# A change to a kernel

A Trainium2 kernel in raw Bass. Each change is traced through the code before it is run; then its result is given, and at the end why.

## The inputs

The reference program's inputs, by name, type and shape:

~~~text
x: float32 [12500, 128]
src: int32 [400000]
dst: int32 [400000]
edge_attr_64: float32 [400000, 64]
L0_gnn_node_W1: float32 [128, 64]
L0_gnn_node_b1: float32 [64]
L0_gnn_node_W2: float32 [64, 64]
L0_gnn_node_b2: float32 [64]
L0_gnn_edge_W1: float32 [64, 64]
L0_gnn_edge_b1: float32 [64]
L0_gnn_edge_W2: float32 [64, 64]
L0_gnn_edge_b2: float32 [64]
L0_gnn_msg_W1: float32 [192, 64]
L0_gnn_msg_b1: float32 [64]
L0_gnn_msg_W2: float32 [64, 64]
L0_gnn_msg_b2: float32 [64]
L0_gnn_upd_W1: float32 [192, 64]
L0_gnn_upd_b1: float32 [64]
L0_gnn_upd_W2: float32 [64, 128]
L0_gnn_upd_b2: float32 [128]
L0_gnn_ln_g: float32 [128]
L0_gnn_ln_b: float32 [128]
~~~

## The kernel

This version passes the check below. Parts that the changes do not touch are left out, as marked.

~~~python
import numpy as np
import concourse.bass as bass
import concourse.mybir as mybir
from contextlib import ExitStack
F32, I32, U8 = mybir.dt.float32, mybir.dt.int32, mybir.dt.uint8
ALU, ACT, AX = mybir.AluOpType, mybir.ActivationFunctionType, mybir.AxisListType
ds = bass.ds
P = 128
H = 64
D = 128
W = 64
TILES = 5
UE = TILES * P
HALF = UE // 2
ROUND = 25
# ... lines 16 to 22 stand in the diff
GN = 500
GJ = 4
GP = GN // GJ
NB = 512
EPS = 1e-5
SPECIAL = [1, 3, 5, 7, 9, 11, 13, 15, 17, 19, 21, 23]
COLS = dict(vector=53, scalar=75)
COLBUF = 4
LEADIN = 4
HALF_AT = 13
LIST_AT = (21, 8)
# ... lines 34 to 41 stand in the diff
        program(nc, a, out, stack)
def program(nc, a, out, stack):
    def sb(name, shape, dt):
        return stack.enter_context(nc.sbuf_tensor(name, shape, dt))
    def ps(name, shape, dt=F32):
        return stack.enter_context(nc.psum_tensor(name, shape, dt))
    def sem(name):
        return stack.enter_context(nc.semaphore(name))
    N = a["x"].shape[0]
    E = a["edgeT"].shape[1]
    UNITS = E // UE
    GROUPS = N // GN
    ROUNDS = UNITS // ROUND
    WINDOWS = -(-N // W)
    NPAD = N + W
    assert UNITS * UE == E and ROUNDS * ROUND == UNITS and GROUPS * GN == N and ROUNDS == GROUPS
    assert sum(CHUNKS) == ROUND and LEAD + max(AT.values()) < ROUND
    PAIRS = -(-N // (2 * NB))
    whole = N // (2 * NB)
    left = N - whole * 2 * NB
    assert PAIRS == whole + 1 and 0 < left <= NB and left % GJ == 0
# ... lines 63 to 65 left out
    byte_list = {who: nc.dram_tensor("bytes_for_" + who, (LISTED * LOAD[who],), I32, kind="Internal").ap() for who in COLS}
    assert all(LISTED >= UNITS + LEADIN + ROUND and LISTED * LOAD[who] % P == 0 for who in COLS)
    agg = sb("agg", [P, NPAD], F32)
    dst = sb("dst", [P, E // P], I32)
# ... lines 70 to 72 left out
    src = sb("src", [P, E // P], I32)
    win_start = sb("win_start", [1, UNITS], I32)
    flags = sb("flags", [1, 2], I32)
    iota = sb("iota", [P, W], F32)
    iota_p = sb("iota_p", [P, 1], F32)
    w_e1 = sb("w_e1", [P, P], F32)
# ... lines 79 to 88 left out
    ones = sb("ones", [P, P], F32)
    w_ab = sb("w_ab", [P, 2 * H], F32)
    b_ab = sb("b_ab", [P, 2, H], F32)
    w_ux = sb("w_ux", [D, H], F32)
    of_count = sb("of_count", [H + 1, H], F32)
    w_ug = sb("w_ug", [H + 1, H], F32)
    b_u1 = sb("b_u1", [H, 1], F32)
    w_u2 = sb("w_u2", [H + 1, D], F32)
    ln_g = sb("ln_g", [P, D], F32)
    ln_b = sb("ln_b", [P, D], F32)
    e_ring = sb("e_ring", [P, sum(CHUNKS[:2]), HALF], F32)
# ... lines 100 to 113 stand in the diff
    SR = 3
# ... lines 115 to 120 stand in the diff
    must = rows[:, 2 * UNITS:2 * UNITS + LEAD + ROUNDS * ROUND]
    spread = sb("spread", [P, 2], F32)
    bad = sb("bad", [P, 3], F32)
    behind = sb("behind", [1, 2], F32)
    dst_raw = sb("dst_raw", [P, TILES], I32)
    src_raw = sb("src_raw", [P, TILES], I32)
    dst_f = sb("dst_f", [P, TILES], F32)
    a_rows = work[:, 0:TILES * H].rearrange("p (k n) -> p k n", n=H)
    iota_k = sb("iota_k", [P, W], F32)
    def piece_of_work(k, rows, shape=None):
        t = work[0:rows, k * BANK:(k + 1) * BANK]
# ... lines 132 to 134 left out
    mean = piece_of_work(3, H + 1)
# ... lines 136 to 138 left out
    stats = sb("stats", [GP, GJ, 6], F32)
    mv = sb("mv", [GP, GJ, 2], F32)
    rstd = sb("rstd", [GP, GJ], F32)
    var = sb("var", [GP, GJ], F32)
    half = sb("half", [GP, GJ], F32)
    bits = sb("bits", [GP, GJ], I32)
    p_hid = ps("p_hid", [P, 2, BANK])
    p_pre = ps("p_pre", [P, 2, BANK])
    p_sum = ps("p_sum", [P, 2, BANK])
# ... lines 148 to 151 left out
    p_iota, p_row = p_const[:, 0:W], p_const[H:P, W:W + 1]
    p_ab = [p_pre[:, :, :], p_sum[:, :, :]]
    p_w, p_a, p_u, p_flag = p_last[:, 0:2 * H], p_last[:, 2 * H:3 * H], p_last[0:H + 1, 3 * H:5 * H], p_last[0:1, 400:401]
    spans = [(k, min(BANK, UNITS - k), bank) for k, bank in zip(range(0, UNITS, BANK), (p_const, p_last))]
    assert spans[-1][0] + spans[-1][1] == UNITS
    CUT = BANK // 4
    pieces = [(k + at, min(CUT, c - at), at, bank) for k, c, bank in spans for at in range(0, c, CUT)]
# ... lines 159 to 175 left out
    s_sta = [sem(f"a_stored{i}") for i in range(SR)]
    s_stb = [sem(f"b_stored{i}") for i in range(SR)]
# ... lines 178 to 185 left out
    e_in = [sem(f"e_in{i}") for i in range(2)]
    d_in = [sem(f"dst_row_in{i}") for i in range(2)]
    a_in = [sem(f"a_in{i}") for i in range(RING)]
    b_in = [sem(f"b_in{i}") for i in range(BRING)]
    list_in = [sem(f"column_list_in{i}") for i in range(2)]
    lead_in = sem("first_columns_in")
    s_cols = sem("column_nodes_in")
    s_byte = sem("column_bytes")
    s_stl = sem("column_bytes_stored")
    s_nt = sem("nodes_kept")
    col_ok = dict(vector=sem("columns_by_vector"), scalar=sem("columns_by_scalar"))
    second_mm = sem("second_mm")
# ... lines 198 to 203 stand in the diff
    sum_ok = sem("sum_ok")
    marks = {str(e.engine): sem(f"mark{n}") for n, e in enumerate((nc.sync, nc.gpsimd, nc.tensor, nc.scalar, nc.vector))}
    gen = {n: sem("gen_" + n) for n in ("in", "b", "hid_mm", "hid", "pre_mm", "pre", "msg", "hot", "sum", "done", "v")}
    bias_loads = [(vecs[:, 0:1], a["node_b2"].unsqueeze(1)), (vecs[:, 1:2], a["edge_b2"].unsqueeze(1)),
                  (b_m1[:, :], a["msg_b1"].unsqueeze(0))]
    first_fold = [(n2T[:, :], a["node_W2T"]), (wm1[:, :, :], a["msg_W1"].rearrange("(w k) n -> k w n", k=H))]
    fold_loads = [(e2T[:, :], a["edge_W2T"]), (m2T[:, :], a["msg_W2T"]), (u1g[:, :], a["upd_W1"][D:D + H, :]),
                  (vecs[:, 2:3], a["msg_b2"].unsqueeze(1))]
    def by(who, units):
        return COLS[who] * len(SPECIAL) * units // ROUND
    assert sum(COLS.values()) == P and len(SPECIAL) % COLBUF == 0
    assert all(by(who, k + 1) - by(who, k) <= LOAD[who] for who in COLS for k in range(ROUND))
    EARLY = BLAG
    FIRST = EARLY * TILES
    later_loads = [
        (w_e1[0:H, 0:H], a["edge_W1"]), (w_e1[H:P, H:P], a["edge_W1"]),
        (b_e1[0:H, :], a["edge_b1"].unsqueeze(1)), (b_e1[H:P, :], a["edge_b1"].unsqueeze(1)),
        (w_ux[:, :], a["upd_W1"][0:D, :]), (b_u1[:, :], a["upd_b1"].unsqueeze(1)),
        (w_u2[0:H, :], a["upd_W2"]), (w_u2[H:H + 1, :], a["upd_b2"].unsqueeze(0)),
# ... lines 223 to 235 left out
    def stores(k, which):
        return len([n for n in range(k) if n % SR == which])
    def table_rows(table, k):
        first, gs, n = pair_of[k]
        return table[first:first + gs * n, :].rearrange("(g p j) n -> p g (j n)", g=gs, j=GJ)
    def staged(k, which):
        _, gs, n = pair_of[k]
        return to_ab[0:n // GJ, k % SR, which, 0:gs * GJ, :].rearrange("p (g j) n -> p g (j n)", j=GJ)
    def sync_nodes(eng):
        LAG = 3
        eng.dma_start(w_n1[:, :], a["node_W1"]).then_inc(s_wx, 16)
        for k in range(PAIRS + LAG):
            if k < PAIRS:
                first, gs, n = pair_of[k]
                if k >= XR:
                    eng.wait_ge(s_h, k - XR + 1)
                eng.dma_start(xT[k % XR][:, 0:gs * n], a["xT"][:, first:first + gs * n]).then_inc(s_x[k % XR], 16)
            if k == 0:
                for rows in (slice(0, H), slice(H, P)):
                    eng.dma_start(b_n1[rows, :], a["node_b1"].unsqueeze(1)).then_inc(s_bx, 16)
# ... lines 256 to 260 left out
            if k >= LAG:
                g = k - LAG
                eng.wait_ge(s_abc, g + 1)
                eng.dma_start(table_rows(b_table, g), staged(g, 1)).then_inc(s_stb[g % SR], 16)
        eng.dma_start(src[:, FIRST:], a["src"][:, FIRST:]).then_inc(s_src, 16)
        store_column_bytes(eng)
    def a_table_stored(eng):
        for i in range(SR):
            eng.wait_ge(s_sta[i], 16 * stores(PAIRS, i))
        eng.wait_ge(s_pad, 16)
    def pool_nodes(eng):
        eng.iota(iota[:, :], [[1, W]], base=0, channel_multiplier=0,
                 allow_small_or_imprecise_dtypes=True).then_inc(s_pool, 1)
        eng.iota(iota_p[:, :], [[0, 1]], base=-H, channel_multiplier=1,
# ... lines 275 to 281 left out
        for k in range(PAIRS):
            eng.wait_ge(s_abc, k + 1)
            eng.dma_start(table_rows(a_table, k), staged(k, 0)).then_inc(s_sta[k % SR], 16)
        for i in range(SR):
            eng.wait_ge(s_stb[i], 16 * stores(PAIRS, i))
    def scalar_nodes(eng):
# ... lines 288 to 290 left out
        for k in range(PAIRS):
            if k < PAIRS:
                _, gs, n = pair_of[k]
                eng.wait_ge(s_h, k + 1)
                if k >= SR:
                    eng.wait_ge(s_ab, k - SR + 1)
# ... lines 297 to 299 left out
                first, _, _ = pair_of[k]
# ... lines 301 to 307 left out
            if k == 5:
                eng.dma_start(dst[:, :], a["dst"]).then_inc(s_dst, 16)
            if k == PAIRS - 2:
                for who, words in column_parts():
                    eng.dma_start(words, a["cols_" + who]).then_inc(s_cols, 16)
        for to, of in later_loads:
            eng.dma_start(to, of).then_inc(s_w2, 16)
    def tensor_nodes(eng):
# ... lines 316 to 325 left out
        def node_tables(k):
# ... lines 327 to 330 left out
            rows = n // GJ
# ... lines 332 to 344 left out
        for k, part in enumerate((0, 0, 1)):
# ... lines 346 to 366 left out
        eng.wait_ge(s_abc, PAIRS)
# ... lines 368 to 370 left out
    def vector_nodes(eng):
# ... lines 372 to 377 left out
        eng.memset(w_e1[H:P, 0:H], 0.0).then_inc(s_const, 1)
        eng.memset(msg[:, :, :, H:H + 1], 1.0).then_inc(s_const, 1)
# ... lines 380 to 382 left out
        def late_fold():
            eng.wait_ge(s_fold, 2)
            eng.tensor_copy(w_ug[:, :], p_u[:, 0:H]).then_inc(s_fcopy, 1)
            eng.tensor_copy(wa_ring[0:H, :, :], p_u[0:H, H:2 * H].unsqueeze(1).to_broadcast([H, RING, H])).then_inc(s_fcopy, 1)
        def window_starts():
            eng.wait_ge(s_dst, 16)
            first = dst[0:1, :].rearrange("p (u t) -> p u t", t=TILES)[:, :, 0]
            eng.tensor_copy(win_start[:, :], first).then_inc(s_v, 1)
            eng.tensor_copy(startf[:, :], first).then_inc(s_sf, 1)
        def column_bytes():
            eng.wait_ge(s_cols, 16 * len(COLS))
# ... lines 394 to 398 left out
        def constants():
# ... lines 400 to 404 left out
            eng.tensor_copy(p_row, iota_p[H:P, :]).then_inc(s_const, 1)
        def local_dst(piece):
            at0, c, at, bank = pieces[piece]
            def step():
                def view(t):
                    return t.rearrange("p (u t) -> p u t", t=TILES)
                eng.wait_ge(s_v, 1)
                eng.wait_ge(s_sf, 1)
                eng.tensor_tensor(view(local(at0 * TILES, (at0 + c) * TILES)), view(dst[:, at0 * TILES:(at0 + c) * TILES]),
                                  bank[:, at:at + c].unsqueeze(2).to_broadcast([P, c, TILES]),
                                  ALU.subtract).then_inc(s_local, 1)
            return step
        def schedule():
            eng.wait_ge(s_pool, 4)
            eng.wait_ge(s_v, 3)
            eng.tensor_tensor(ahead[:, :], startf[:, :], must[:, 0:UNITS], ALU.subtract).then_inc(s_v, 1)
# ... lines 421 to 424 left out
        def marks_of_bad():
# ... lines 426 to 429 left out
            eng.tensor_tensor(bad[:, 2:3], bad[:, 0:1], bad[:, 1:2], ALU.add).then_inc(s_v, 1)
        def piece_end(which, op, piece):
            at0, c, _, _ = pieces[piece]
            def step():
                eng.wait_ge(s_local, piece + 1)
                eng.tensor_reduce(ends[:, which, piece:piece + 1], local(at0 * TILES, (at0 + c) * TILES), AX.X, op)\
                   .then_inc(s_ends, 1)
# ... lines 437 to 441 left out
        steps = [local_dst(n) for n in range(len(pieces))]
# ... lines 443 to 445 left out
        for k in range(PAIRS):
# ... lines 447 to 451 left out
            if k >= SR:
                eng.wait_ge(s_sta[s], 16 * stores(k, s))
                eng.wait_ge(s_stb[s], 16 * stores(k, s))
            rows, parts = n // GJ, gs * GJ
            eng.tensor_tensor(to_ab[0:rows, s, :, 0:parts, :].rearrange("p t q n -> p q t n"),
                              p_ab[k % 2][0:rows, 0:gs, :].rearrange("p g (j t n) -> p (g j) t n", j=GJ, t=2),
                              b_ab[0:rows, :, :].unsqueeze(1).to_broadcast([rows, parts, 2, H]), ALU.add).then_inc(s_abc, 1)
            for step in beside.get(k, []):
                step()
        for step in [column_bytes] + steps[2:] + [both_ends, schedule, marks_of_bad, constants]:
# ... lines 462 to 465 left out
        eng.tensor_tensor(flags[:, 1:2], p_flag, behind[:, 1:2], ALU.add).then_inc(s_flag, 1)
    def wait_alone(eng, s, value):
        eng.wait_ge(s, value)
        if not isinstance(value, int):
            eng.sem_inc(marks[str(eng.engine)], 1)
    def window_starts_of(eng, u, n=WORDS):
        _, starts = nc.values_load_multi_w_load_instructions(
            win_start[0:1, ds(u, n)], engines=[eng.engine], min_val=0, max_val=N - 1,
# ... lines 474 to 476 left out
    def next_start(eng, r, i):
        if not isinstance(r, int):
            return window_starts_of(eng, r * ROUND + i, 1)[0]
        u = r * ROUND + i
        if u % WORDS == 0:
            loaded[str(eng.engine)] = window_starts_of(eng, u, min(WORDS, UNITS - u))
        return loaded[str(eng.engine)][u % WORDS]
    def chunk_of(i):
        c = next(c for c in range(len(CHUNKS)) if i < sum(CHUNKS[:c + 1]))
        return c, i - sum(CHUNKS[:c])
    def spot(i):
        c, at = chunk_of(i)
        return SLOT_AT[c % 2] + at
    def chunk_value(r, c, each):
        return each * ((len(CHUNKS) // 2) * r + c // 2 + 1)
    def b_slot(i):
        return i % BLAG if i < ROUND - 1 else BLAG
    def gathered(i):
        return [k for k in range(TILES) if not (i in SPECIAL and k == TILES - 1)]
    def b_value(r, i):
        each = [16 * len(gathered(j)) for j in range(ROUND) if b_slot(j) == b_slot(i)]
        so_far = [16 * len(gathered(j)) for j in range(i + 1) if b_slot(j) == b_slot(i)]
        return sum(each) * r + sum(so_far)
    def cols_value(who, r, i):
        k = SPECIAL.index(i)
        chunks = next(c for c in range(i + LEADIN) if by(who, c) >= COLS[who] * (k + 1))
        return r * ROUND + chunks
    def part_of(who, chunk, part, parts):
        first, last = by(who, chunk), by(who, chunk + 1)
        cut = first + (-(-(last - first) // (2 * WORDS)) * WORDS if parts == 2 else last - first)
        return (first, cut) if part == 0 else (cut, last)
    def loaded_columns(eng, who, chunk, part=0, parts=1):
        first, last = part_of(who, chunk, part, parts)
        at, n = first - by(who, chunk), -(-(last - first) // WORDS) * WORDS
        _, starts = nc.values_load_multi_w_load_instructions(
            lists[who][:, chunk, at:at + n], engines=[eng.engine], min_val=0, max_val=4 * (N - 1),
            skip_runtime_bounds_check_because="an edge's source is a node")
        return starts
    def copied_columns(eng, who, copy, chunk, starts, part=0, parts=1):
        first, last = part_of(who, chunk, part, parts)
        of = [nT_bytes[:, ds(start, 4)] for start in starts[0:last - first]]
        for j in range(last - first):
            if j % 6 == 0:
                for ap in of[j:j + 6]:
                    eng.lower_ap(ap)
            special, at = divmod(first + j, COLS[who])
            at += COLS["vector"] if who == "scalar" else 0
            end = copy(colbuf[:, special % COLBUF, at:at + 1].bitcast(U8), of[j])
        return end
    def column_parts():
        at = 0
        for who in COLS:
            words = LISTED * LOAD[who] // P
            yield who, all_cols[:, at:at + words]
            at += words
    def store_column_bytes(eng):
        eng.wait_ge(s_byte, 1)
        for who, words in column_parts():
# ... lines 535 to 548 stand in the diff
                steps[at](eng, GROUPS - 1, None)
        with eng.Else():
# ... lines 551 to 557 stand in the diff
                general(eng)
            with eng.Fori(0, GROUPS) as g:
# ... lines 560 to 578 stand in the diff
        return eng.activation(msg[:, i % 2, :, 0:H], of, ACT.Silu)
# ... lines 580 to 586 stand in the diff
        for who in COLS:
            eng.dma_start(lists[who][:, at:at + n, :].rearrange("o k n -> o (k n)"),
# ... lines 589 to 605 stand in the diff
        eng.wait_ge(lead_in, 32)
        eng.wait_ge(s_nt, PAIRS)
        for chunk in range(LEADIN):
            starts_a = loaded_columns(eng, "scalar", chunk, 0, 2)
# ... lines 610 to 617 stand in the diff
                first = r * (ROUND * UE) + i * UE
                here = slice(spot(i), spot(i) + n)
                wait_alone(eng, second_mm, r * ROUND + i + LEAD - CHUNKS[c - 1])
                cols = a["edgeT"][:, ds(first, n * UE)].rearrange("k (u c) -> k u c", c=UE)
                for part in range(2):
                    eng.dma_start(e_ring[part * H:(part + 1) * H, here, :], cols[:, :, part * HALF:(part + 1) * HALF])\
                       .then_inc(e_in[c % 2], 16)
                eng.dma_start(dst_ring[:, here, :].rearrange("p u c -> p (u c)"),
                              a["dst_row"][ds(first, n * UE)].partition_broadcast(H)).then_inc(d_in[c % 2], 16)
            start = next_start(eng, r, i)
            wait_alone(eng, second_mm, r * ROUND + i + 1)
            eng.dma_start(wa_ring[H:P, i % RING, :], a_table[ds(start, W), :]).then_inc(a_in[i % RING], 16)
            if i in LIST_AT:
                half = LIST_AT.index(i)
                copied = r * ROUND + LEADIN + (HALF_AT if half == 0 else 0)
                chunk, n = ((r + 1) * ROUND, HALF_AT) if half == 0 else (r * ROUND + HALF_AT, ROUND - HALF_AT)
# ... lines 634 to 641 stand in the diff
            if u >= BLAG:
                wait_alone(eng, pre_mm, u - BLAG + 1)
            for k in gathered(i):
# ... lines 645 to 733 stand in the diff
        eng.dma_start(u_xT[:, :], a["xT"][:, ds(g * GN, GN)]).then_inc(s_ux, 16)
        eng.dma_start(u_x[:, :, :], a["x"][ds(g * GN, GN), :].rearrange("(p j) n -> p j n", j=GJ)).then_inc(s_ux, 16)
    def up_store(eng, g, u):
        wait_alone(eng, s_uo, g + 1)
        eng.dma_start(out[ds(g * GN, GN), :].rearrange("(p j) n -> p j n", j=GJ), o[:, :, :]).then_inc(s_out, 16)
    def up_stored(eng, g, u):
# ... lines 740 to 746 stand in the diff
        eng.matmul(p_inv, of_count[:, :], agg[0:H + 1, ds(g * GN, GN)], start=True, stop=True).then_inc(s_un, 1)
    def up_layer1(eng, g, u):
        wait_alone(eng, s_ux, g * 32 + 32)
        wait_alone(eng, s_um, g + 1)
        eng.matmul(p_up, w_ux[:, :], u_xT[:, :], start=True, stop=False)
        eng.matmul(p_up, w_ug[:, :], mean[:, :], start=False, stop=True).then_inc(s_uu, 1)
    def up_layer2(eng, g, u):
        wait_alone(eng, s_uh, g + 1)
        for j in range(GJ):
            last = eng.matmul(p_down[:, j * D:(j + 1) * D], u_hid[:, j:GN:GJ], w_u2[:, :], start=True, stop=True)
        last.then_inc(s_ud, 1)
# ... lines 758 to 767 left out
    def up_mean(eng, g, u):
        cols = ds(g * GN, GN)
# ... lines 770 to 772 left out
        eng.tensor_scalar(mean[H:H + 1, :], agg[H:H + 1, cols], 1.0, None, ALU.min)
        eng.tensor_tensor(mean[0:H, :], agg[0:H, cols], p_inv, ALU.mult).then_inc(s_um, 1)
    def moments(eng, g, k):
        for j in range(GJ):
            last = eng.bn_stats(stats[:, j, :], y[:, j, :])
        link(eng, g, k, last)
        for j in range(GJ):
            last = eng.bn_aggr(mv[:, j, :], stats[:, j, :])
        link(eng, g, k + 1, last)
        link(eng, g, k + 2, eng.tensor_scalar(var[:, :], mv[:, :, 1], EPS, None, ALU.add))
        link(eng, g, k + 3, eng.tensor_scalar(bits[:, :], var[:, :].bitcast(I32), 1, None, ALU.logical_shift_right))
        link(eng, g, k + 4, eng.tensor_scalar(rstd[:, :].bitcast(I32), bits[:, :], -1, ROOT_GUESS, ALU.mult, ALU.add))
        for n in range(NEWTON):
# ... lines 786 to 788 left out
            link(eng, g, m + 2, eng.scalar_tensor_tensor(rstd[:, :], half[:, :], 1.5, rstd[:, :], ALU.add, ALU.mult))
    def normed(eng, to):
        for j in range(GJ):
            last = eng.tensor_scalar(to[:, j, :], y[:, j, :], mv[:, j, 0:1], rstd[:, j:j + 1], ALU.subtract, ALU.mult)
        return last
    def wide(t):
        return t[0:GP, :].unsqueeze(1).to_broadcast([GP, GJ, D])
    def up_sum(eng, g, u):
        wait_alone(eng, s_ud, g + 1)
        link(eng, g, 3, eng.tensor_tensor(y[:, :, :], p_down.rearrange("p (j n) -> p j n", n=D), u_x[:, :, :], ALU.add))
# ... lines 799 to 801 left out
    def up_affine(eng, g, u):
        link(eng, g, 5 + MOMENTS, eng.tensor_tensor(z[:, :, :], z[:, :, :], wide(ln_g), ALU.mult))
        link(eng, g, 6 + MOMENTS, eng.tensor_tensor(z[:, :, :], z[:, :, :], wide(ln_b), ALU.add))
    def up_sum2(eng, g, u):
        link(eng, g, 7 + MOMENTS, eng.tensor_tensor(y[:, :, :], z[:, :, :], u_x[:, :, :], ALU.add))
# ... lines 807 to 809 left out
    sync_updates = {AT["load"]: up_load, AT["store"]: up_store, AT["stored"]: up_stored}
    tensor_updates = {AT["count"]: up_count, AT["up"]: up_layer1, AT["down"]: up_layer2}
    scalar_updates = {AT["hidden"]: up_hidden}
    vector_updates = {AT["ready"]: up_ready, AT["mean"]: up_mean, AT["sum"]: up_sum, AT["norm1"]: up_norm1, AT["affine"]: up_affine,
                      AT["sum2"]: up_sum2, AT["norm2"]: up_norm2}
    def sync_general(eng):
        with eng.Fori(0, UNITS) as u:
            wait_alone(eng, gen["done"], u + 1)
            for part in range(2):
                eng.dma_start(e_ring[part * H:(part + 1) * H, 0, :], a["edgeT"][:, ds(u * UE + part * HALF, HALF)])\
                   .then_inc(gen["in"], 16)
            eng.dma_start(src_raw[:, :], a["src"][:, ds(u * TILES, TILES)]).then_inc(gen["in"], 16)
            eng.dma_start(dst_raw[:, :], a["dst"][:, ds(u * TILES, TILES)]).then_inc(gen["in"], 16)
    def pool_general(eng):
        a_table_stored(eng)
        for u in range(EARLY):
            eng.wait_ge(b_in[b_slot(u)], 16 * len(gathered(u)))
        with eng.Fori(0, UNITS) as u:
            wait_alone(eng, gen["in"], 64 * u + 64)
            for k in range(TILES):
# ... lines 830 to 835 left out
    def tensor_general(eng):
        with eng.Fori(0, UNITS) as u:
            wait_alone(eng, gen["in"], 64 * u + 64)
            eng.matmul(p_hid[:, 0, 0:HALF], w_e1[:, :], e_ring[:, 0, :], start=True, stop=True).then_inc(gen["hid_mm"], 1)
            wait_alone(eng, gen["hid"], u + 1)
            for k in range(TILES):
                last = eng.matmul(p_pre[:, 0, k * H:(k + 1) * H], comb[0:H, 0, k * P:(k + 1) * P], wa_ring[0:H, 0, :],
                                  start=True, stop=True)
            last.then_inc(gen["pre_mm"], 1)
            wait_alone(eng, gen["msg"], u + 1)
            with eng.Fori(0, WINDOWS) as k:
                wait_alone(eng, gen["hot"], u * WINDOWS + k + 1)
                window_sums(eng, 0).then_inc(gen["sum"], 1)
    def scalar_general(eng):
        with eng.Fori(0, UNITS) as u:
            wait_alone(eng, gen["hid_mm"], u + 1)
            scalar_hidden(eng, 0, 0).then_inc(gen["hid"], 1)
            wait_alone(eng, gen["pre"], u + 1)
            scalar_message(eng, 0, b_ring[:, 0, :, :]).then_inc(gen["msg"], 1)
    def vector_general(eng):
        with eng.Fori(0, UNITS) as u:
            links = u * (3 + 2 * WINDOWS)
            wait_alone(eng, gen["b"], 32 * TILES * u + 32 * TILES)
            wait_alone(eng, gen["pre_mm"], u + 1)
            rows = b_ring[:, 0, :, :]
            eng.tensor_tensor(rows, p_pre[:, 0, 0:TILES * H].rearrange("p (k n) -> p k n", n=H), rows, ALU.add)\
               .then_inc(gen["v"], 1)
            wait_alone(eng, gen["v"], links + 1)
            eng.tensor_tensor(rows, rows, a_rows[:, :, :], ALU.add).then_inc(gen["pre"], 1)
            eng.tensor_copy(dst_f[:, :], dst_raw[:, :]).then_inc(gen["v"], 1)
            eng.tensor_scalar(iota_k[:, :], iota[:, :], float(-W), None, ALU.add).then_inc(gen["v"], 1)
            wait_alone(eng, gen["v"], links + 3)
            with eng.Fori(0, WINDOWS) as k:
                here = links + 3 + 2 * k
                eng.tensor_scalar(iota_k[:, :], iota_k[:, :], float(W), None, ALU.add).then_inc(gen["v"], 1)
                wait_alone(eng, gen["v"], here + 1)
                eng.tensor_tensor(hot_ring[:, 0, :, :], dst_f[:, :].unsqueeze(2).to_broadcast([P, TILES, W]),
                                  iota_k[:, :].unsqueeze(1).to_broadcast([P, TILES, W]), ALU.is_equal)\
                   .then_inc(gen["hot"], 1)
                wait_alone(eng, gen["sum"], u * WINDOWS + k + 1)
                window = agg[0:H + 1, ds(k * W, W)]
                eng.tensor_tensor(window, window, p_sum[0:H + 1, 0, 0:W], ALU.add).then_inc(gen["v"], 1)
                wait_alone(eng, gen["v"], here + 2)
            eng.sem_inc(gen["done"], 1)
    with nc.Block() as block:
# ... lines 881 to 887 stand in the diff
            pool_nodes(eng)
            eng.wait_ge(s_src, 16)
            pool_gathers(eng, range(EARLY))
            eng.wait_ge(s_src, 32)
            eng.wait_ge(s_flag, 1)
            outside = eng.value_load(flags[0:1, 0:1], min_val=0, max_val=2 * P)
            with eng.If(outside == 0):
                pool_gathers(eng, range(EARLY, UNITS))
            with eng.Else():
                pool_general(eng)
        @block.tensor
        def _(eng):
            tensor_nodes(eng)
            eng.wait_ge(s_nt, PAIRS)
# ... lines 902 to 913 stand in the diff
            eng.sem_inc(sum_ok, 1)
# ... lines 915 to 921 stand in the diff
            "upd_W1", "upd_b1", "upd_W2", "upd_b2", "ln_g", "ln_b"]
    d = {k: g[k] for k in keep}
    d["xT"] = g["x"].T
    d["edgeT"] = g["edge_attr_64"].T
    for k in ("node_W2", "edge_W2", "msg_W2"):
        d[k + "T"] = g[k].T
    for k in ("src", "dst"):
        d[k] = g[k].reshape(-1, P).T
    d["dst_row"] = g["dst"].reshape(-1)
    special = g["src"].reshape(-1, ROUND, TILES, P)[:, SPECIAL, TILES - 1, :]
    chunks = special.shape[0] * ROUND
    for who, (first, last) in dict(vector=(0, COLS["vector"]), scalar=(COLS["vector"], P)).items():
        part = special[:, :, first:last].reshape(-1)
        at = [COLS[who] * len(SPECIAL) * k // ROUND for k in range(chunks + 1)]
        listed = np.zeros((LISTED, LOAD[who]), part.dtype)
        for k in range(chunks):
            listed[k, 0:at[k + 1] - at[k]] = part[at[k]:at[k + 1]]
        d["cols_" + who] = listed.reshape(P, -1)
    return {k: np.ascontiguousarray(t) for k, t in d.items()}
def kernel(**inputs):
# ... lines 942 to 944 left out
    arrays = {f"in_{k}": t for k, t in _laid_out(inputs).items()}
    aps = {k[3:]: nc.dram_tensor(k, t.shape, mybir.dt.from_np(t.dtype), kind="ExternalInput").ap()
           for k, t in arrays.items()}
# ... lines 948 to 951 left out
~~~

## The check

Each version is built for the chip and then run in the instruction-level simulator with its race detector on. The run must end, and the outputs must be finite and agree with the reference within bounds. A version can fail by a data race, a semaphore race, a deadlock, NaN or inf, wrong values, a read of memory that it has not written, or a refusal by the build. The simulator fills memory that was never written with NaN and refuses most reads of bytes that still belong to an earlier tile.

## Change 1, to the kernel above

~~~diff
--- before.py
+++ after.py
@@ -16,7 +16,11 @@
 CHUNKS = [5, 4, 4, 4, 4, 4]
 SLOT_AT = [0, 5]
 RING = 5
-HOTS = 3
+HOTS = 4
+COMBS = 3
+SUMS = 4
+AHEAD = 2
+ADD_LAG = 3
 BRING = 9
 BLAG = BRING - 1
 LEAD = 5
@@ -34,8 +38,8 @@
 LOAD = dict(vector=32, scalar=40)
 LISTED = 656
 WORDS = 4
-AT = dict(load=0, ready=0, count=1, mean=2, up=3, hidden=4, down=5, sum=6, norm1=7, affine=8, sum2=9, norm2=10,
-          store=15, stored=17)
+AT = dict(load=0, ready=2, count=3, mean=4, up=5, hidden=6, down=7, sum=8, norm1=9, affine=10, sum2=11, norm2=12,
+          store=17, stored=19)
 BANK = 512
 def build(nc, a, out):
     with ExitStack() as stack:
@@ -100,14 +104,13 @@
     in_ring = sum(CHUNKS[:2]) * UE
     dst_ring = upper[:, 0:in_ring].bitcast(I32).rearrange("p (s c) -> p s c", c=UE)
     win_from = upper[:, in_ring:in_ring + UNITS]
-    lists = {who: sb("columns_for_" + who, [1, LEADIN + ROUND, LOAD[who]], I32) for who in COLS}
     colbuf = sb("colbuf", [H, COLBUF, P], F32)
     ident = sb("ident", [P, P], F32)
     b_ring = sb("b_ring", [P, BRING, TILES, H], F32)
     wa_ring = sb("wa_ring", [P, RING, H], F32)
     hot_ring = sb("hot_ring", [P, HOTS, TILES, W], F32)
     all_cols = hot_ring[:, :, :, :].rearrange("p s t w -> p (s t w)").bitcast(I32)[:, 0:sum(LISTED * LOAD[who] // P for who in COLS)]
-    comb = sb("comb", [P, 2, UE], F32)
+    comb = sb("comb", [P, COMBS, UE], F32)
     msg = sb("msg", [P, 2, TILES, H + 1], F32)
     work = sb("work", [P, 8 * BANK], F32)
     XR = 4
@@ -115,6 +118,13 @@
     xT = [work[:, k * 2 * NB:(k + 1) * 2 * NB] for k in range(XR)]
     n1 = [comb[:, 0, 0:NB], comb[:, 1, 0:NB], b_ring[:, 0:2, :, :].rearrange("p s t n -> p (s t n)")[:, 0:NB]]
     to_ab = sb("to_ab", [P, SR, 2, 2 * GJ, H], F32)
+    lists, at = {}, 0
+    for who in COLS:
+        words = (LEADIN + ROUND) * LOAD[who]
+        lists[who] = to_ab[0:1, :, :, :, :].rearrange("o s t q n -> o (s t q n)").bitcast(I32)[:, at:at + words]\
+            .rearrange("o (k n) -> o k n", n=LOAD[who])
+        at += words
+    assert at <= SR * 2 * 2 * GJ * H
     pad = sb("pad", [W, H], F32)
     rows = e_ring[0:1, :, :].rearrange("p s c -> p (s c)")
     startf, ahead = rows[:, 0:UNITS], rows[:, UNITS:2 * UNITS]
@@ -198,6 +208,7 @@
     hid_mm = sem("hid_mm")
     hid_ok = sem("hid_ok")
     hot_ok = sem("hot_ok")
+    comb_ok = sem("comb_ok")
     pre_mm = sem("pre_mm")
     msg_ok = sem("msg_ok")
     sum_mm = sem("sum_mm")
@@ -535,14 +546,19 @@
             eng.dma_start(byte_list[who].rearrange("(p c) -> p c", p=P), words).then_inc(s_stl, 16)
     def a_value(r, i):
         return 16 * ((ROUND // RING) * r + i // RING + 1)
-    def choose(eng, first, body, general, steps, last=None):
+    def choose(eng, first, units, general, steps, last=None):
+        def step(i):
+            r, j = divmod(i, ROUND)
+            if r and j - LEAD in steps:
+                steps[j - LEAD](eng, r - 1, i)
+        def no_step(i):
+            pass
         eng.wait_ge(s_flag, 1)
         outside = eng.value_load(flags[0:1, 0:1], min_val=0, max_val=2 * P)
         off_schedule = eng.value_load(flags[0:1, 1:2], min_val=0, max_val=2 * P + 1)
         with eng.If(off_schedule == 0):
             first(eng)
-            for r in range(ROUNDS):
-                body(eng, r, r - 1, {LEAD + at: step for at, step in steps.items()} if r else {})
+            units(eng, 0, UNITS, step)
             if last:
                 last(eng)
             for at in sorted(steps):
@@ -551,7 +567,7 @@
             with eng.If(outside == 0):
                 first(eng)
                 with eng.Fori(0, ROUNDS) as r:
-                    body(eng, r, None, {})
+                    units(eng, r, ROUND, no_step)
                 if last:
                     last(eng)
             with eng.Else():
@@ -560,19 +576,22 @@
                 for at in sorted(steps):
                     steps[at](eng, g, None)
     def second_layer(eng, k, i):
-        return eng.matmul(p_pre[:, i % 2, k * H:(k + 1) * H], comb[:, i % 2, k * P:(k + 1) * P],
+        return eng.matmul(p_pre[:, i % 2, k * H:(k + 1) * H], comb[:, i % COMBS, k * P:(k + 1) * P],
                           wa_ring[:, i % RING, :], start=k == 0, stop=False)
-    def source_term(eng, i, slot):
-        n = len(gathered(i))
+    def source_term(eng, i, j, slot):
+        n = len(gathered(j))
         last = eng.matmul(p_pre[:, i % 2, 0:n * H], ident[:, :],
                           b_ring[:, slot, 0:n, :].rearrange("p k n -> p (k n)"), start=False, stop=n == TILES)
-        if i in SPECIAL:
-            last = eng.matmul(p_pre[:, i % 2, n * H:(n + 1) * H], colbuf[:, SPECIAL.index(i) % COLBUF, :],
+        if j in SPECIAL:
+            last = eng.matmul(p_pre[:, i % 2, n * H:(n + 1) * H], colbuf[:, SPECIAL.index(j) % COLBUF, :],
                               w_ab[0:H, H:2 * H], start=False, stop=True)
         return last
+    def sums_of(i):
+        at = i % SUMS // 2 * W
+        return p_sum[0:H + 1, i % 2, at:at + W]
     def window_sums(eng, i):
         for k in range(TILES):
-            last = eng.matmul(p_sum[0:H + 1, i % 2, 0:W], msg[:, i % 2, k, :],
+            last = eng.matmul(sums_of(i), msg[:, i % 2, k, :],
                               hot_ring[:, i % HOTS, k, :], start=k == 0, stop=k == TILES - 1)
         return last
     def scalar_message(eng, i, of):
@@ -580,7 +599,7 @@
     def scalar_hidden(eng, i, bank):
         for part in range(2):
             rows = slice(part * H, (part + 1) * H)
-            last = eng.activation(comb[0:H, i % 2, part * HALF:(part + 1) * HALF], p_hid[rows, bank, 0:HALF],
+            last = eng.activation(comb[0:H, i % COMBS, part * HALF:(part + 1) * HALF], p_hid[rows, bank, 0:HALF],
                                   ACT.Silu, bias=b_e1[rows, :])
         return last
     def load_list(eng, chunk, at, n, done):
@@ -589,17 +608,21 @@
                           byte_list[who][ds(chunk * LOAD[who], n * LOAD[who])].unsqueeze(0)).then_inc(done, 16)
     def sync_first(eng):
         eng.wait_ge(s_stl, 16 * len(COLS))
+        a_table_stored(eng)
+        for i in range(SR):
+            eng.wait_ge(s_stb[i], 16 * stores(PAIRS, i))
         load_list(eng, 0, 0, LEADIN, lead_in)
         load_list(eng, LEADIN, LEADIN, HALF_AT, list_in[0])
-        a_table_stored(eng)
     def sync_last(eng):
         eng.wait_ge(list_in[0], 32 * ROUNDS + 32)
     def vector_first(eng):
         eng.wait_ge(lead_in, 32)
         eng.wait_ge(s_nt, PAIRS)
         for chunk in range(LEADIN):
-            starts_v = loaded_columns(eng, "vector", chunk)
-            copied_columns(eng, "vector", eng.tensor_copy, chunk, starts_v).then_inc(col_ok["vector"], 1)
+            starts_v = loaded_columns(eng, "vector", chunk, 0, 2)
+            copied_columns(eng, "vector", eng.tensor_copy, chunk, starts_v, 0, 2)
+            starts_v = loaded_columns(eng, "vector", chunk, 1, 2)
+            copied_columns(eng, "vector", eng.tensor_copy, chunk, starts_v, 1, 2).then_inc(col_ok["vector"], 1)
     def vector_last(eng):
         wait_alone(eng, sum_ok, ROUNDS * ROUND + 1)
     def scalar_first(eng):
@@ -610,8 +633,9 @@
             copied_columns(eng, "scalar", eng.copy, chunk, starts_a, 0, 2)
             starts_a = loaded_columns(eng, "scalar", chunk, 1, 2)
             copied_columns(eng, "scalar", eng.copy, chunk, starts_a, 1, 2).then_inc(col_ok["scalar"], 1)
-    def sync_round(eng, r, g, steps):
-        for i in range(ROUND):
+    def sync_units(eng, base, n, step):
+        for k in range(n):
+            r, i = place(base, k)
             c, at = chunk_of(i)
             if at == 0:
                 n = CHUNKS[c]
@@ -634,8 +658,7 @@
                 wait_alone(eng, col_ok["vector"], copied)
                 wait_alone(eng, col_ok["scalar"], copied)
                 load_list(eng, chunk + LEADIN, LEADIN + half * HALF_AT, n, list_in[half])
-            if i in steps:
-                steps[i](eng, g, None)
+            step(k)
     def pool_gathers(eng, units):
         for u in units:
             r, i = divmod(u, ROUND)
@@ -645,89 +668,117 @@
                 eng.indirect_dma_start(b_ring[:, b_slot(i), k, :], None, b_table,
                                        bass.IndirectOffsetOnAxis(ap=src[:, u * TILES + k:u * TILES + k + 1], axis=0))\
                    .then_inc(b_in[b_slot(i)], 16)
+    def place(r, i):
+        q, j = divmod(i, ROUND)
+        return r + q if q else r, j
     def hidden_mm(eng, r, i):
-        c, at = chunk_of(i)
+        rr, j = place(r, i)
+        c, at = chunk_of(j)
         if at == 0:
-            wait_alone(eng, e_in[c % 2], chunk_value(r, c, 32))
-        eng.matmul(p_hid[:, i % 2, 0:HALF], w_e1[:, :], e_ring[:, spot(i), :], start=True, stop=True)\
+            wait_alone(eng, e_in[c % 2], chunk_value(rr, c, 32))
+        eng.matmul(p_hid[:, i % 2, 0:HALF], w_e1[:, :], e_ring[:, spot(j), :], start=True, stop=True)\
            .then_inc(hid_mm, 1)
-    def tensor_round(eng, r, g, steps):
+    def tensor_units(eng, r, n, step):
+        base = r * ROUND
+        def sums(i):
+            wait_alone(eng, hot_ok, base + i + 1)
+            if i >= SUMS:
+                wait_alone(eng, sum_ok, base + i - SUMS + 2)
+            eng.wait_ge(msg_ok, base + i + 1)
+            window_sums(eng, i).then_inc(sum_mm, 1)
         hidden_mm(eng, r, 0)
         hidden_mm(eng, r, 1)
-        for i in range(ROUND):
-            done = r * ROUND + i + 1
-            wait_alone(eng, a_in[i % RING], a_value(r, i))
-            wait_alone(eng, hot_ok, done)
+        wait_alone(eng, hid_ok, base + 1)
+        hidden_mm(eng, r, 2)
+        for i in range(n):
+            rr, j = place(r, i)
+            done = base + i + 1
+            wait_alone(eng, a_in[j % RING], a_value(rr, j))
+            wait_alone(eng, comb_ok, done)
+            if i >= 2:
+                wait_alone(eng, msg_ok, done - 2)
             eng.wait_ge(hid_ok, done)
             for k in range(TILES):
                 last = second_layer(eng, k, i)
             last.then_inc(second_mm, 1)
-            if i + 2 < ROUND:
-                hidden_mm(eng, r, i + 2)
+            if i + 3 < n:
+                eng.wait_ge(hid_ok, done + 1)
+                hidden_mm(eng, r, i + 3)
+            if i >= 2:
+                sums(i - 2)
+            wait_alone(eng, b_in[b_slot(j)], b_value(rr, j))
+            if j in SPECIAL:
+                for who in COLS:
+                    wait_alone(eng, col_ok[who], cols_value(who, rr, j))
+            source_term(eng, i, j, b_slot(j)).then_inc(pre_mm, 1)
+            step(i)
+        for i in (n - 2, n - 1):
+            sums(i)
+    def scalar_units(eng, r, n, step):
+        base = r * ROUND
+        def front(i):
+            eng.wait_ge(hid_mm, base + i + 1)
+            scalar_hidden(eng, i, i % 2).then_inc(hid_ok, 1)
+        def message(i):
+            eng.wait_ge(pre_mm, base + i + 1)
+            scalar_message(eng, i, p_pre[:, i % 2, 0:TILES * H].rearrange("p (k n) -> p k n", n=H)).then_inc(msg_ok, 1)
+        for i in range(AHEAD):
+            front(i)
+        for i in range(n):
+            rr, j = place(r, i)
+            if i + AHEAD < n:
+                front(i + AHEAD)
+            if j in (0, HALF_AT):
+                wait_alone(eng, list_in[j // HALF_AT], 32 * rr + 32)
+            starts_a = loaded_columns(eng, "scalar", j + LEADIN, 0, 2)
+            copied_columns(eng, "scalar", eng.copy, j + LEADIN, starts_a, 0, 2)
+            starts_a = loaded_columns(eng, "scalar", j + LEADIN, 1, 2)
             if i >= 1:
-                eng.wait_ge(msg_ok, done - 1)
-                window_sums(eng, i - 1).then_inc(sum_mm, 1)
-            wait_alone(eng, b_in[b_slot(i)], b_value(r, i))
-            if i in SPECIAL:
-                for who in COLS:
-                    wait_alone(eng, col_ok[who], cols_value(who, r, i))
-            source_term(eng, i, b_slot(i)).then_inc(pre_mm, 1)
-            if i in steps:
-                steps[i](eng, g, None)
-        wait_alone(eng, sum_ok, r * ROUND + ROUND - 1)
-        eng.wait_ge(msg_ok, r * ROUND + ROUND)
-        window_sums(eng, ROUND - 1).then_inc(sum_mm, 1)
-    def scalar_round(eng, r, g, steps):
-        def front(i):
-            eng.wait_ge(hid_mm, r * ROUND + i + 1)
-            scalar_hidden(eng, i, i % 2).then_inc(hid_ok, 1)
-        front(0)
-        for i in range(ROUND):
-            if i + 1 < ROUND:
-                front(i + 1)
-            if i in (0, HALF_AT):
-                wait_alone(eng, list_in[i // HALF_AT], 32 * r + 32)
-            starts_a = loaded_columns(eng, "scalar", i + LEADIN, 0, 2)
-            copied_columns(eng, "scalar", eng.copy, i + LEADIN, starts_a, 0, 2)
-            starts_a = loaded_columns(eng, "scalar", i + LEADIN, 1, 2)
-            eng.wait_ge(pre_mm, r * ROUND + i + 1)
-            scalar_message(eng, i, p_pre[:, i % 2, 0:TILES * H].rearrange("p (k n) -> p k n", n=H)).then_inc(msg_ok, 1)
-            copied_columns(eng, "scalar", eng.copy, i + LEADIN, starts_a, 1, 2).then_inc(col_ok["scalar"], 1)
-            if i in steps:
-                steps[i](eng, g, None)
-    def vector_round(eng, r, g, steps):
-        def front(i):
-            c, at = chunk_of(i)
-            u = r * ROUND + i
+                message(i - 1)
+            copied_columns(eng, "scalar", eng.copy, j + LEADIN, starts_a, 1, 2).then_inc(col_ok["scalar"], 1)
+            step(i)
+        message(n - 1)
+    def vector_units(eng, r, n, step):
+        base = r * ROUND
+        def hot_of(i):
             eng.tensor_tensor(hot_ring[:, i % HOTS, :, :],
-                              dst[:, ds(u * TILES, TILES)].bitcast(F32).unsqueeze(2).to_broadcast([P, TILES, W]),
-                              p_iota.unsqueeze(1).to_broadcast([P, TILES, W]), ALU.is_equal)
+                              dst[:, ds((base + i) * TILES, TILES)].bitcast(F32).unsqueeze(2).to_broadcast([P, TILES, W]),
+                              p_iota.unsqueeze(1).to_broadcast([P, TILES, W]), ALU.is_equal).then_inc(hot_ok, 1)
+        def comb_of(i):
+            rr, j = place(r, i)
+            c, at = chunk_of(j)
             if at == 0:
-                wait_alone(eng, d_in[c % 2], chunk_value(r, c, 16))
-            eng.scalar_tensor_tensor(comb[H:P, i % 2, :], dst_ring[:, spot(i), :], win_from[:, ds(u, 1)],
-                                     p_row.to_broadcast([H, UE]), ALU.subtract, ALU.is_equal).then_inc(hot_ok, 1)
+                wait_alone(eng, d_in[c % 2], chunk_value(rr, c, 16))
+            if i >= COMBS:
+                wait_alone(eng, second_mm, base + i - COMBS + 1 + LEAD)
+            eng.scalar_tensor_tensor(comb[H:P, i % COMBS, :], dst_ring[:, spot(j), :], win_from[:, ds(base + i, 1)],
+                                     p_row.to_broadcast([H, UE]), ALU.subtract, ALU.is_equal).then_inc(comb_ok, 1)
         def add_sums(i):
-            u = r * ROUND + i
-            start = next_start(eng, r, i)
+            rr, j = place(r, i)
+            u = base + i
+            start = next_start(eng, rr, j)
             eng.wait_ge(sum_mm, u + 1)
             window = agg[0:H + 1, ds(start, W)]
             wait_alone(eng, sum_ok, u + 1)
-            eng.tensor_tensor(window, window, p_sum[0:H + 1, i % 2, 0:W], ALU.add).then_inc(sum_ok, 1)
-        front(0)
-        for i in range(ROUND):
-            if i == 1:
-                wait_alone(eng, second_mm, r * ROUND + 1 + LEAD)
-            if i + 1 < ROUND:
-                front(i + 1)
-            if i in (0, HALF_AT):
-                wait_alone(eng, list_in[i // HALF_AT], 32 * r + 32)
-            starts_v = loaded_columns(eng, "vector", i + LEADIN)
-            copied_columns(eng, "vector", eng.tensor_copy, i + LEADIN, starts_v).then_inc(col_ok["vector"], 1)
-            if i >= 1:
-                add_sums(i - 1)
-            if i in steps:
-                steps[i](eng, g, r * ROUND + i + 1)
-        add_sums(ROUND - 1)
+            eng.tensor_tensor(window, window, sums_of(i), ALU.add).then_inc(sum_ok, 1)
+        for i in range(AHEAD):
+            comb_of(i)
+        for i in range(n):
+            rr, j = place(r, i)
+            if i + AHEAD < n:
+                comb_of(i + AHEAD)
+            hot_of(i)
+            if j in (0, HALF_AT):
+                wait_alone(eng, list_in[j // HALF_AT], 32 * rr + 32)
+            starts_v = loaded_columns(eng, "vector", j + LEADIN, 0, 2)
+            copied_columns(eng, "vector", eng.tensor_copy, j + LEADIN, starts_v, 0, 2)
+            starts_v = loaded_columns(eng, "vector", j + LEADIN, 1, 2)
+            copied_columns(eng, "vector", eng.tensor_copy, j + LEADIN, starts_v, 1, 2).then_inc(col_ok["vector"], 1)
+            if i >= ADD_LAG:
+                add_sums(i - ADD_LAG)
+            step(i)
+        for i in range(n - ADD_LAG, n):
+            add_sums(i)
     def nothing(eng):
         pass
     def up_load(eng, g, u):
@@ -740,7 +791,7 @@
         wait_alone(eng, s_out, g * 16 + 16)
     def up_ready(eng, g, u):
         if u is not None:
-            wait_alone(eng, sum_ok, u)
+            wait_alone(eng, sum_ok, u - ADD_LAG + 2)
         eng.sem_inc(s_uc, 1)
     def up_count(eng, g, u):
         wait_alone(eng, s_uc, g + 1)
@@ -881,7 +932,7 @@
         @block.sync
         def _(eng):
             sync_nodes(eng)
-            choose(eng, sync_first, sync_round, sync_general, sync_updates, sync_last)
+            choose(eng, sync_first, sync_units, sync_general, sync_updates, sync_last)
             eng.wait_ge(s_out, 16 * GROUPS)
         @block.gpsimd
         def _(eng):
@@ -902,12 +953,12 @@
             eng.sem_inc(second_mm, LEAD)
             eng.wait_ge(s_w2, 16 * len(later_loads))
             eng.wait_ge(s_const, 4)
-            choose(eng, nothing, tensor_round, tensor_general, tensor_updates)
+            choose(eng, nothing, tensor_units, tensor_general, tensor_updates)
         @block.scalar
         def _(eng):
             scalar_nodes(eng)
             eng.wait_ge(s_w2, 16 * len(later_loads))
-            choose(eng, scalar_first, scalar_round, scalar_general, scalar_updates)
+            choose(eng, scalar_first, scalar_units, scalar_general, scalar_updates)
         @block.vector
         def _(eng):
             vector_nodes(eng)
@@ -915,7 +966,7 @@
             eng.sem_inc(gen["done"], 1)
             eng.wait_ge(s_pool, 5)
             eng.wait_ge(s_stl, 16 * len(COLS))
-            choose(eng, vector_first, vector_round, vector_general, vector_updates, vector_last)
+            choose(eng, vector_first, vector_units, vector_general, vector_updates, vector_last)
 def _laid_out(inputs):
     g = {k.removeprefix("L0_gnn_"): np.asarray(t) for k, t in inputs.items()}
     keep = ["x", "node_W1", "node_b1", "node_b2", "edge_W1", "edge_b1", "edge_b2", "msg_W1", "msg_b1", "msg_b2",
~~~

### Trace

1. Hunks in order.
- Constants: HOTS 3→4; new COMBS=3, SUMS=4, AHEAD=2, ADD_LAG=3; AT shifted by 2 from `ready` on.
- SBUF: `lists` moves into row 0 of `to_ab`; `comb` gets 3 slots, `hot_ring` 4.
- New semaphore `comb_ok`.
- `choose`: one flat run of UNITS, or a Fori of ROUND.
- `second_layer`, `sums_of`, `window_sums`, `scalar_hidden`: new slots in `comb` and `p_sum`; `source_term` takes i and j.
- `sync_first` waits for all table stores before list loads; vector columns load in two parts.
- `sync_units`, `tensor_units`, `scalar_units`, `vector_units` replace the rounds; `up_ready` changes its count; call sites follow.

2. Space. `lists` frees 29·72·4 = 8352 bytes per partition. `hot_ring` adds 5·64·4 = 1280 and `comb` adds 640·4 = 2560. The net is 4512 bytes less. The views need 2088 words and `to_ab` has 3·2·8·64 = 3072. Fits.

3. Do list loads overwrite table staging still being read? `sync_first` runs `a_table_stored(eng)` and waits each `s_stb` to 16·stores before `load_list`. Those stores themselves followed `s_abc`, so the vector writes are also behind. Readers wait `lead_in` 32 or `list_in`. The reload at j=21 waits for `col_ok` ≥ 25r+17, which is four lead-in chunks plus trips 0..12, exactly slots up to 16. Closed.

4. Vector list parts. A chunk of 26 columns gives a cut of ceil(26/8)·4 = 16, then 10 columns read as 12 words, 16..28 of 32. In bounds. The single increment follows the second part.

5. `comb`. `comb_of(3)` writes slot 0 after `second_mm` ≥ 0+3-3+1+5 = 6, so unit 0's second layer is complete. Does Scalar, which has no such wait, overwrite slot 0 early? `front(3)` waits `hid_mm` 4; `hidden_mm(3)` is issued at trip 0 after `second_layer(0)`. The Trainium skill's TensorE page states that matmuls start and end in program order. Closed. In the Fori form, slots 0..2 of a new round follow `add_sums(24)`, which waited for `sum_mm` of unit 24.

6. `p_hid`: `hidden_mm(i+3)` writes bank (i+1)%2 after `eng.wait_ge(hid_ok, done + 1)`, hence after `front(i+1)`. `p_pre`: `second_layer(i)` waits `msg_ok` ≥ i-1, so `message(i-2)` has left that bank. Both are ordered for the whole bank.

7. `msg` has two slots. `message(i)` waits `pre_mm` i+1; `source_term(i)` follows `sums(i-2)` on TensorE, so slot i%2 is free. `hot_ring`: `hot_of(i)` reuses unit i-4's slot; `add_sums(i-4)` in vector trip i-1 waited for its `sum_mm`. Closed.

8. `colbuf`. In trip i vector copies chunk i+4 after `comb_of(i+2)`, so `second_layer(i-1)` and with it `source_term(i-2)` are complete. At i=4 special 4 starts to replace special 0, unit 1. In the tail, trip 24 writes special 13 over special 9, unit 19; `add_sums(20)` in trip 23 implies sums(20) at TensorE trip 22, past source 21. Scalar has `front` or the earlier `message` for the same purpose. Closed.

9. Is there a cycle? Vector trip i needs second layer i-1, whose `comb_of(i-1)` came in vector trip i-3. `add_sums(i-3)` needs sums(i-3), issued at TensorE trip i-1, before source i-1. Source j needs columns from vector trips up to j-2 at most. Scalar trip i needs `hidden_mm(i+2)`, issued at TensorE trip i-1. Scalar emits `message(i-2)` in trip i-1 after `front(i+1)`, whose `hidden_mm(i+1)` is from TensorE trip i-2. No cycle. Sync at k=9 waits `second_mm` 10, five units done, while `hidden_mm(9)` is issued at trip 6. Closed.

10. `up_ready` at j=7: the wait is for `sum_ok` ≥ u-1 = 25r+6, units up to 25r+4 added. The earlier form ran at j=5 with `u` = 25r+6, the same value. The last step, `stored`, lies at 19+5 = 24 < 25. Updates chain ready 7, count 8, mean 9, up 10, hidden 11, down 12, each behind its producer's trip.

11. `p_sum`. `sums_of(i)` takes bank i%2 and column `i % SUMS // 2 * W`:
- unit 0: bank 0, columns 0..63
- unit 1: bank 1, columns 0..63
- unit 2: bank 0, columns 64..127
- unit 3: bank 1, columns 64..127
- unit 4: bank 0, columns 0..63

Data reuse first: sums(4) waits `sum_ok` ≥ 4-4+2 = 2. The counter starts at 1 and `add_sums(0)` makes it 2, so unit 0's columns have been read. A start flag in bank 0 clears written bits only, and unit 2's group is already finished in TensorE order. Values are safe.

12. Is the bank itself safe? `add_sums(0)` reads bank 0, partitions 0..64, in vector trip 3. TensorE issues sums(2) into bank 0, same partitions, at trip 4. Its waits are `hot_ok` ≥ 3 (vector trip 2) and `msg_ok` ≥ 3; `if i >= SUMS` skips `sum_ok`. Does another wait cover it? `second_layer(4)` needs `comb_ok` 5, given by `comb_of(4)` in vector trip 2. Source 3 needs `col_ok` 5 (by(5) = 127 ≥ 106), vector trip 0. Message 2 depends on source 2. None is behind vector trip 3. In reverse, `add_sums(0)` waits only for `sum_mm` ≥ 1. Nothing orders the two.

13. A middle trip, i=100: sums(100) writes bank 0, columns 0..63, after `sum_ok` ≥ 98, which `add_sums(96)` gives. `add_sums(98)` reads bank 0, columns 64..127, in vector trip 101. `hot_of(100)` and `comb_of(102)` are both in vector trip 100. Again unordered, and so every unit. In the old code `hot_ok` for unit i came after `add_sums(i-3)`, and `window_sums(i-1)` shared its bank only with i-3, so that bank was ordered; lengthening the lag and splitting banks by columns removed it.

14. The Trainium skill's PSUM page says a TensorE write and a VectorE access to one bank and quadrant collide even at disjoint columns, and that guards must be by bank and quadrant. Quadrants 0 to 2 are shared here. Ordinary byte overlap is absent, so detection rests on bank conflicts being examined, which the check's race class names.

15. Weighing: data slots, lists, counts and space all close. The remaining fault is the unordered use of a `p_sum` bank by `window_sums(i)` and `add_sums(i-2)`, present on every schedule as a missing order, first at units 2 and 0. The forecast is a race reported as a PSUM bank conflict. The doubt is whether a conflict at disjoint columns is reported; without that, the version should pass.

Verdict before the run: it fails with a data race (chance of passing: 39 in 100).

### Result

The version failed with a data race.

~~~text
PsumBankConflict: PSUM bank conflict (core 0): PE WRITE(p_sum) and the earlier DVE READ(p_sum) both use PSUM bank 4, partitions 0-31, and nothing orders them: the earlier instruction is DVE instruction #274 and engine PE is only synchronized with DVE instructions through #220.
Prior Instruction I-156196 : DVE TensorTensor out=[dt.float32@agg_set:R[DVE_tmp_156199][[12564, 65], [1, 64]]] in=[dt.float32@agg_set:R[DVE_tmp_156199][[12564, 65], [1, 64]], dt.float32@p_sum_set:[[1024, 65], [1, 64]]] op=AluOpType.add  update:S[sum_ok]++1
Current Instruction I-16335 :  PE Matmult wait:S[msg_ok]>=3 out=[dt.float32@p_sum_set+64:[[1024, 65], [1, 64]]] in=[dt.float32@hot_ring_set+640:[[1280, 128], [1, 64]], dt.float32@msg_set:[[650, 128], [1, 65]]] start_tensor_calc=True stop_tensor_calc=False tile_size=(128, 128) tile_position=(0, 0) 
~~~

## Trying a fix

Step 12 found it: `p_sum_set+64` is sums(2), DVE #274 is `add_sums(0)`, same bank 4; PE knows DVE only through #220. `sums(i)` must wait for `add_sums(i-2)`, which raises `sum_ok` to base+i. Waiting there keeps `ADD_LAG` and all new slots; no other bank is free.

~~~diff
--- before.py
+++ after.py
@@ -683,6 +683,6 @@
         def sums(i):
             wait_alone(eng, hot_ok, base + i + 1)
-            if i >= SUMS:
-                wait_alone(eng, sum_ok, base + i - SUMS + 2)
+            if i >= 2:
+                wait_alone(eng, sum_ok, base + i)
             eng.wait_ge(msg_ok, base + i + 1)
             window_sums(eng, i).then_inc(sum_mm, 1)
~~~

Every second use of a `p_sum` bank now follows the add that read it; units 0 and 1 of a Fori round are ordered by `hot_ok`. The risk is a cycle: sums(i), at TensorE trip i+2, needs vector trip i+1, which needs only second layer i and sums(i-2), both from trip i. The tail adds follow likewise. No count or space changes. What remains is a later fault that the early stop hid, perhaps in left-out lines. Chance of passing: 83 in 100.

The patched version passed the check.

The run confirms a cure in the simulator, for the reported pair and the later ones; the patched version was not run on a chip. It gives up overlap of `sums(i)` with `add_sums(i-2)`; the upper columns no longer shorten that wait. "needs only" is false: vector trip i+1 can also wait for `d_in`, `list_in` and update steps. "no other bank is free" rests partly on left-out PSUM allocations.

## Why change 1 failed

The deciding rule is the bank rule of the Trainium skill's PSUM page: order by bank and quadrant, not by column. Before the change, `hot_ok` came late enough to imply the add that had last read the bank; for the last unit of a round a wait on `sum_ok` did this. The new guard counted a column slot's reuse instead.

A chip can be harmed: the skill says overlapping accesses to one bank and quadrant raise `PSUM_COLLISION` and mostly give the reader wrong data. The overlap on a chip is not run.

The trace in hindsight. The forecast was right, by the right cause. Step 12 found the reported pair, and step 14's bank rule decided it.

Step 13's "and so every unit" is too wide: units 0 and 1 have no earlier `add_sums` reader in the flat run, and in later Fori rounds the previous `add_sums` tail precedes `hot_of(0)`. The missing order starts at unit 2.

Step 12's "waits only for `sum_mm` ≥ 1" is false: `add_sums(0)` also waits `sum_ok` ≥ 1, primed by `eng.sem_inc(sum_ok, 1)`; this orders nothing against `sums(2)`.

Step 14 says that the check's race class names bank conflicts; the check as printed names only data races and semaphore races. The result settles step 15's doubt: bank conflicts at disjoint columns are reported. The patched version's pass bears out the cause.

To carry over. When a PSUM ring is deepened by placing more slots in the same banks, count the reuse wait by bank and quadrant rather than by column slot: a TensorE write and a VectorE or ScalarE access to the same bank and quadrant must be ordered, one way or the other, even at disjoint columns.
